# The low part of the x split moved from a VectorE subtract to a ScalarE negate plus an accumulating GpSimd-queue DMA, with the quantiser input loads interleaved in the same queue

A Trainium2 kernel in raw Bass, reviewed for correctness before it was run.

## The reference

~~~python
import numpy as np
import jax
import jax.numpy as jnp
def _softmax(x, axis=-1):
    return jax.nn.softmax(x, axis=axis)
def _gelu(x):
    return jax.nn.gelu(x, approximate=True)
def _silu(x):
    return jax.nn.silu(x)
def _sigmoid(x):
    return jax.nn.sigmoid(x)
def _layernorm(x, axis=-1, eps=1e-05):
    m = jnp.mean(x, axis=axis, keepdims=True)
    v = jnp.var(x, axis=axis, keepdims=True)
    return (x - m) / jnp.sqrt(v + eps)
def _scatter_add(tgt, idx, src, axis=0):
    return tgt.at[idx].add(src)
def _segment_sum(src, seg, n):
    return jax.ops.segment_sum(src, seg, n)
kernel_name = 'mk_adaln_ffn_d2_seqx_r4_f29fa9'
def setup_inputs(seed: int=0):
    np.random.seed(seed)
    _w = jnp.asarray
    def _rec_inputs():
        import jax
        import jax.numpy as jnp
        _rk = jax.random.key(seed)
        x = -7.109e-05 + 0.9999 * jax.random.normal(jax.random.fold_in(_rk, 1), (8, 256, 1024), jnp.float32)
        _lenS = 256 - jax.random.randint(jax.random.fold_in(_rk, 7), (8,), 0, max(1, 256 // 4) + 1, jnp.int32)
        _lenS2 = 256 - jax.random.randint(jax.random.fold_in(_rk, 8), (8,), 0, max(1, 256 // 4) + 1, jnp.int32)
        condB_thresholds = jax.random.uniform(jax.random.fold_in(_rk, 11), (8,), jnp.float32, 0.0, 1.82799)
        condB_deltas = jax.random.uniform(jax.random.fold_in(_rk, 12), (8,), jnp.float32, 0.0, 0.0232459)
        condB_zeropoints = jax.random.uniform(jax.random.fold_in(_rk, 13), (8,), jnp.float32, 0.0, 243)
        itok_B_0_2 = jax.random.randint(jax.random.fold_in(_rk, 14), (8,), 0, 3, jnp.int32)
        return (x, condB_thresholds, condB_deltas, condB_zeropoints, itok_B_0_2)
    x, condB_thresholds, condB_deltas, condB_zeropoints, itok_B_0_2 = _rec_inputs()
    def _L0_cond_setup():
        import jax, jax.numpy as jnp
        import numpy as np
        N_LEVELS = 64
        key = jax.random.key(seed)
        k1, k2, k3, k4 = jax.random.split(key, 4)
        x = jax.random.normal(k1, (4, 1024, 1024), dtype=jnp.float32)
        G = 4
        thresholds = jnp.sort(jax.random.uniform(k2, (G,), minval=0.2, maxval=3.0))[::-1].astype(jnp.float32)
        deltas = (jax.random.uniform(k3, (G,)) * 0.02 + 0.005).astype(jnp.float32)
        zero_points = jnp.round(jax.random.uniform(k4, (G,)) * (N_LEVELS - 1)).astype(jnp.float32)
        return {'x': x, 'thresholds': thresholds, 'deltas': deltas, 'zero_points': zero_points}
    _L0_cond_all = _L0_cond_setup()
    _L0_cond_in = {k: v for k, v in _L0_cond_all.items() if k in ()}
    del _L0_cond_all
    def _L0_ffn_setup():
        import jax, jax.numpy as jnp
        import numpy as np
        LORA_SCALE = 16.0 / jnp.sqrt(16.0)
        TOP_K = 2
        key = jax.random.key(seed)
        k1, k2, k3, k4 = jax.random.split(key, 4)
        B_, S, D, O, E, R = (4, 512, 1024, 1024, 4, 16)
        x = jax.random.normal(k1, (B_, S, D), dtype=jnp.float32)
        router_w = jax.random.normal(k2, (E, D), dtype=jnp.float32) * 0.02
        A = jax.random.normal(k3, (E, R, D), dtype=jnp.float32) * 0.02
        B = jax.random.normal(k4, (O,), dtype=jnp.float32)
        B = jax.random.normal(k4, (E, O, R), dtype=jnp.float32) * 0.02
        return {'x': x, 'router_w': router_w, 'A': A, 'B': B}
    _L0_ffn_all = _L0_ffn_setup()
    _L0_ffn_in = {k: v for k, v in _L0_ffn_all.items() if k in ('router_w', 'A', 'B')}
    del _L0_ffn_all
    def _L1_cond_setup():
        import jax, jax.numpy as jnp
        import numpy as np
        B, S, D_IN, D_OUT = (4, 512, 1024, 1024)
        R, NUM_LABELERS = (32, 5)
        LORA_SCALING = 16 / 32
        key = jax.random.key(seed)
        k1, k2, k3, k4, k5 = jax.random.split(key, 5)
        x = jax.random.normal(k1, (B, S, D_IN), dtype=jnp.float32)
        labeler_index = jax.random.randint(k2, (B,), 0, NUM_LABELERS, dtype=jnp.int64)
        W = jax.random.normal(k3, (D_OUT, D_IN), dtype=jnp.float32) * 0.02
        lora_A = jax.random.normal(k4, (NUM_LABELERS, D_IN, R), dtype=jnp.float32) * 0.02
        lora_B_w = jax.random.normal(k5, (D_OUT, R), dtype=jnp.float32) * 0.02
        return {'x': x, 'labeler_index': labeler_index, 'W': W, 'lora_A': lora_A, 'lora_B_w': lora_B_w}
    _L1_cond_all = _L1_cond_setup()
    _L1_cond_in = {k: v for k, v in _L1_cond_all.items() if k in ('W', 'lora_A', 'lora_B_w')}
    del _L1_cond_all
    def _L1_ffn_setup():
        import jax, jax.numpy as jnp
        import numpy as np
        B, T, D_IN, D_OUT = (8, 512, 1024, 1024)
        N_LORAS, RANK = (16, 32)
        SCALING = 1.0
        key = jax.random.key(seed)
        ks = jax.random.split(key, 8)
        std = 1.0 / D_IN ** 0.5
        x = jax.random.normal(ks[0], (B, T, D_IN), dtype=jnp.float32)
        idx = jax.random.randint(ks[1], (B,), 0, N_LORAS)
        gate = jax.nn.one_hot(idx, N_LORAS, dtype=jnp.float32)
        kernel = jax.random.normal(ks[2], (D_IN, D_OUT), dtype=jnp.float32) * std
        bias = jnp.zeros((D_OUT,), dtype=jnp.float32)
        lora_A = jax.random.normal(ks[3], (N_LORAS, RANK, D_IN), dtype=jnp.float32) * std
        lora_B = jax.random.normal(ks[4], (N_LORAS, D_OUT, RANK), dtype=jnp.float32) * 0.01
        lora_A_shared = jax.random.normal(ks[5], (RANK, D_IN), dtype=jnp.float32) * std
        lora_B_shared = jax.random.normal(ks[6], (D_OUT, RANK), dtype=jnp.float32) * 0.01
        return {'x': x, 'gate': gate, 'kernel': kernel, 'bias': bias, 'lora_A': lora_A, 'lora_B': lora_B, 'lora_A_shared': lora_A_shared, 'lora_B_shared': lora_B_shared}
    _L1_ffn_all = _L1_ffn_setup()
    _L1_ffn_in = {k: v for k, v in _L1_ffn_all.items() if k in ('gate', 'kernel', 'bias', 'lora_A', 'lora_B', 'lora_A_shared', 'lora_B_shared')}
    del _L1_ffn_all
    return {'x': x, 'condB_thresholds': condB_thresholds, 'condB_deltas': condB_deltas, 'condB_zeropoints': condB_zeropoints, 'itok_B_0_2': itok_B_0_2, 'L0_ffn_router_w': _L0_ffn_in['router_w'], 'L0_ffn_A': _L0_ffn_in['A'], 'L0_ffn_B': _L0_ffn_in['B'], 'L1_cond_W': _L1_cond_in['W'], 'L1_cond_lora_A': _L1_cond_in['lora_A'], 'L1_cond_lora_B_w': _L1_cond_in['lora_B_w'], 'L1_ffn_gate': _L1_ffn_in['gate'], 'L1_ffn_kernel': _L1_ffn_in['kernel'], 'L1_ffn_bias': _L1_ffn_in['bias'], 'L1_ffn_lora_A': _L1_ffn_in['lora_A'], 'L1_ffn_lora_B': _L1_ffn_in['lora_B'], 'L1_ffn_lora_A_shared': _L1_ffn_in['lora_A_shared'], 'L1_ffn_lora_B_shared': _L1_ffn_in['lora_B_shared']}
def reference(x, condB_thresholds, condB_deltas, condB_zeropoints, itok_B_0_2, L0_ffn_router_w, L0_ffn_A, L0_ffn_B, L1_cond_W, L1_cond_lora_A, L1_cond_lora_B_w, L1_ffn_gate, L1_ffn_kernel, L1_ffn_bias, L1_ffn_lora_A, L1_ffn_lora_B, L1_ffn_lora_A_shared, L1_ffn_lora_B_shared):
    import jax
    import jax.numpy as jnp
    def _L0_cond_ref(x, thresholds, deltas, zero_points):
        import jax, jax.numpy as jnp
        import numpy as np
        N_LEVELS = 64
        G = thresholds.shape[0]
        gi = jnp.sum(jnp.abs(x)[..., None] <= thresholds, axis=-1)
        idx = jnp.minimum(gi, G - 1)
        d = deltas[idx]
        zp = zero_points[idx]
        x_quant = jnp.clip(jnp.round(x / d) + zp, 0, N_LEVELS - 1)
        x_dequant = (x_quant - zp) * d
        return jnp.where(gi == G, jnp.float32(0), x_dequant)
    def _L0_ffn_ref(x, router_w, A, B):
        import jax, jax.numpy as jnp
        import numpy as np
        LORA_SCALE = 16.0 / jnp.sqrt(16.0)
        TOP_K = 2
        D = x.shape[-1]
        flat = x.reshape(-1, D)
        logits = flat @ router_w.T
        topk_vals, topk_idx = jax.lax.top_k(logits, TOP_K)
        sparse = jnp.full_like(logits, -jnp.inf)
        rows = jnp.arange(logits.shape[0])[:, None]
        sparse = sparse.at[rows, topk_idx].set(topk_vals)
        gates = jax.nn.softmax(sparse, axis=-1)
        mid = jnp.einsum('tf,erf->ter', flat, A)
        all_deltas = jnp.einsum('ter,eor->teo', mid, B) * LORA_SCALE
        delta = jnp.einsum('te,teo->to', gates, all_deltas)
        return delta.reshape(*x.shape[:-1], -1)
    def _L1_cond_ref(x, labeler_index, W, lora_A, lora_B_w):
        import jax, jax.numpy as jnp
        import numpy as np
        B, S, D_IN, D_OUT = (4, 512, 1024, 1024)
        R, NUM_LABELERS = (32, 5)
        LORA_SCALING = 16 / 32
        base = jnp.einsum('bsi,oi->bso', x, W)
        labelers_A = lora_A[labeler_index]
        low = jnp.einsum('bsi,bir->bsr', x, labelers_A)
        delta = jnp.einsum('bsr,or->bso', low, lora_B_w) * LORA_SCALING
        return base + delta
    def _L1_ffn_ref(x, gate, kernel, bias, lora_A, lora_B, lora_A_shared, lora_B_shared):
        import jax, jax.numpy as jnp
        import numpy as np
        B, T, D_IN, D_OUT = (8, 512, 1024, 1024)
        N_LORAS, RANK = (16, 32)
        SCALING = 1.0
        base_out = jnp.matmul(x, kernel) + bias
        b = gate.shape[0]
        x_flat = x.reshape(b, -1, x.shape[-1])
        A_eff = jnp.einsum('bn,nri->bri', gate, lora_A)
        B_eff = jnp.einsum('bn,nor->bor', gate, lora_B)
        Ax = jnp.einsum('bri,bti->btr', A_eff, x_flat)
        delta_flat = jnp.einsum('bor,btr->bto', B_eff, Ax)
        Ax_s = jnp.einsum('ri,bti->btr', lora_A_shared, x_flat)
        delta_flat = delta_flat + jnp.einsum('or,btr->bto', lora_B_shared, Ax_s)
        delta = delta_flat.reshape(x.shape[:-1] + (kernel.shape[-1],))
        return base_out + (SCALING * delta).astype(base_out.dtype)
    x = x + _L0_ffn_ref(_L0_cond_ref(x, condB_thresholds, condB_deltas, condB_zeropoints), L0_ffn_router_w, L0_ffn_A, L0_ffn_B)
    x = x + _L1_ffn_ref(_L1_cond_ref(x, itok_B_0_2, L1_cond_W, L1_cond_lora_A, L1_cond_lora_B_w), L1_ffn_gate, L1_ffn_kernel, L1_ffn_bias, L1_ffn_lora_A, L1_ffn_lora_B, L1_ffn_lora_A_shared, L1_ffn_lora_B_shared)
    return x
_drawn_inputs = setup_inputs
def setup_inputs(seed=0):
    import zlib
    import numpy as np
    out = dict(_drawn_inputs(seed))
    spreads = {'L1_ffn_bias': (0.0, 0.1)}
    factors = {'L1_cond_lora_A': 2.748,
     'L1_cond_lora_B_w': 2.745,
     'L1_ffn_lora_A': 2.753,
     'L1_ffn_lora_B': 2.755,
     'L1_ffn_lora_A_shared': 2.772,
     'L1_ffn_lora_B_shared': 2.782}
    for name, (base, spread) in spreads.items():
        noise = np.random.default_rng([zlib.crc32(name.encode()), seed]).standard_normal(out[name].shape)
        drawn = base * np.exp(spread * noise) if base else spread * noise
        out[name] = jnp.asarray(drawn.astype(out[name].dtype))
    for name, factor in factors.items():
        out[name] = (out[name] * factor).astype(out[name].dtype)
    return out
~~~

## The kernel before

This version passed the check below.

Parts that the change does not touch are left out, as marked.

~~~python
import numpy as np
import concourse.bass as bass
from concourse import mybir
F32 = mybir.dt.float32
F32R = mybir.dt.float32r
I16 = mybir.dt.int16
I32 = mybir.dt.int32
U8 = mybir.dt.uint8
ALU = mybir.AluOpType
ACT = mybir.ActivationFunctionType
AX = mybir.AxisListType.X
P = 128
BATCH = 8
TOK = 256
TT = TOK // P
D = 1024
KT = D // P
G = 8
E, R0 = 4, 16
ER = E * R0
RT = ER + E
R = 32
NL = 16
RG = P // NL
NG = R // RG
LAB = 5
HALF = D // 2
HALVES = 2
STEPS = HALVES * KT
BG = P // R
LEVELS = 63.0
TOP_K = 2.0
ZSLOTS = 4
KPARTS = 4
WARM, WARMUPS = 256, 7
LORA0 = 4.0
LORA1 = 0.5
def build(nc, a, out_t, itok):
# ... lines 39 to 45 left out
        t = nc.alloc_sbuf_tensor_at(name, shape, dt, offset=at + after)
        return t[:], at
    p_hi, _ = place("p_hi", [P, HALVES, KT, HALF], F32R)
    p_lo, p_lo_at = place("p_lo", [P, HALVES, KT, HALF], F32R)
    p_hi_at = p_lo_at - HALVES * KT * HALF * 4
    half_bytes = KT * HALF * 4
    val, val_at = place("val", [P, 4, KT, TOK], F32)
    absx, _ = place("absx", [P, KT, TOK], F32)
    level, _ = place("level", [P, 2, KT, TOK], I16)
    inside, _ = place("inside", [P, 2, KT, TOK], U8)
    xq, _ = place("xq", [P, 2, KT, TOK], F32)
    xs, xs_at = place("xs", [P, KT, TOK], F32)
    ost, ost_at = place("ost", [P, TT, D], F32)
    x_hi, x_hi_at = place("x_hi", [P, 2, KT, TOK], F32R)
    x_lo, x_lo_at = place("x_lo", [P, 2, KT, TOK], F32R)
    ub, ub_at = place("ub", [P, 2, KT, 2 * R], F32)
    tb, tb_at = place("tb", [P, 2, D], F32)
    ust, _ = place("ust", [P, 2, BATCH * R], F32)
    ab, ab_at = place("ab", [3 * R, 2, D], F32R)
    ab_raw, _ = place("ab_raw", [3 * R, 2, D], F32, val_at, 3 * KT * TOK * 4)
    ra, _ = place("ra", [P, KT, RT], F32)
    bet, bet_at = place("bet", [P, KT, 2 * ER], F32)
    mg, _ = place("mg", [P, TT, 2 * ER], F32)
    zt, zt_at = place("zt", [P, ZSLOTS, TOK], F32)
    ident, _ = place("ident", [P, P], F32R)
    ones, _ = place("ones", [P, P], F32R)
    small, _ = place("small", [P, 3 * G + BATCH + RG], F32)
    par = small[:, 0:3 * G].rearrange("p (a g) -> p a g", a=3)
    gate_rep, gsel = small[:, 3 * G:3 * G + BATCH], small[:, 3 * G + BATCH:]
    thr, _ = place("thr", [P, G], F32)
    inv, _ = place("inv", [P, G], F32)
# ... lines 77 to 96 left out
    kp_hi, _ = place("kp_hi", [P, KT, HALF], F32R, x_hi_at)
    kp_lo, _ = place("kp_lo", [P, KT, HALF], F32R, x_lo_at)
    bias_raw, _ = place("bias_raw", [P, D], F32, ab_at)
    bias, _ = place("bias", [P, D], F32R, ab_at, D * 4)
# ... lines 101 to 110 left out
    bu, _ = place("bu", [P, 2, 2 * R], F32)
    cbd, _ = place("cbd", [P, BATCH // BG, P], F32, zt_at, TOK * 4)
    bdmask, _ = place("bdmask", [P, P], F32, zt_at, P * 4)
    betp, _ = place("betp", [P, KT, 2 * ER], F32R, ost_at)
    assert arena[0] <= nc.sbuf_usable_end, (arena[0], nc.sbuf_usable_end)
    t_dram = nc.dram_tensor("t_dram", (R, BATCH, D), F32).ap()
    u_dram = nc.dram_tensor("u_dram", (BATCH, P, KT, R), F32).ap()
    bank = [nc.alloc_psum_tensor(f"bank{i}", [P, HALF], F32)[:] for i in range(8)]
# ... lines 119 to 147 left out
    afull, afree, afree_late, tfull = sem("afull"), sem("afree"), sem("afree_late"), sem("tfull")
    cfull, cbd_made = sem("cfull"), sem("cbd_made")
    kp_read = sem("kp_read")
    vfull, v_lo_made, v_made, v_copied = sem("vfull"), sem("v_lo_made"), sem("v_made"), sem("v_copied")
    bwp_padded, bwp_hi_made, bwp_made = sem("bwp_padded"), sem("bwp_hi_made"), sem("bwp_made")
    t_made = sem("t_made")
    kfull, k_sum, kp_hi_made, kp_lo_made = sem("kfull"), sem("k_sum"), sem("kp_hi_made"), sem("kp_lo_made")
    w_hi_made, w_lo_made = sem("w_hi_made"), sem("w_lo_made")
    ufull, u_made = sem("ufull"), sem("u_made")
    ofull, p_hi_made, ofree = sem("ofull"), sem("p_hi_made"), sem("ofree")
    abs_made, levels_made, raised = sem("abs_made"), sem("levels_made"), sem("raised")
    valued, begun, masked, merged = sem("valued"), sem("begun"), sem("masked"), sem("merged")
    mid_made, gate_step, gap_made, exp_made = sem("mid_made"), sem("gate_step"), sem("gap_made"), sem("exp_made")
    gates_made = sem("gates_made")
    mg_made, mgt_full, mgt_made = sem("mg_made"), sem("mgt_full"), sem("mgt_made")
    x_hi_made, x_lo_made = sem("x_hi_made"), sem("x_lo_made")
    bet_hi_made, bet_lo_made, bpfull, bp_made = sem("bet_hi_made"), sem("bet_lo_made"), sem("bpfull"), sem("bp_made")
    bp_lo_made, bp_copied = sem("bp_lo_made"), sem("bp_copied")
    mg_zeroed = sem("mg_zeroed")
    bufull, bu_made = sem("bufull"), sem("bu_made")
    zfull, zt_made = sem("zfull"), sem("zt_made")
    XPARTS = 2
    XK = KT // XPARTS
    RING = len(obank)
    CRING = len(cols)
    TILES = TT * HALVES
    AHEAD = 2
    LAGS = [(2, 4, 5, 6, 7, 9), (2, 3, 3, 4, 4, 5), (3, 4, 4, 5, 6, 8), (3, 6, 6, 7, 8, 10), (2, 5, 5, 6, 8, 9), (2, 3, 3, 3, 4, 5), (1, 2, 2, 4, 4, 5), (2, 2, 3, 3, 4, 6)]
    TAKEN = [0, 1, 0, 2, 2, 2, 1, 1, 1, 1, 1, 1, 1, 1, 1, 1, 1, 2]
    ORDER = [(c, g) for c in range(BATCH) for g in range(G)]
    SLOTS = STEPS + BATCH * KT
    LAST = STEPS + BATCH * KT - 8
# ... lines 180 to 183 left out
    GROUPS = [ORDER[starts[i]:starts[i + 1]] for i in range(SLOTS)] + [[]]
    DONE = [max([-1] + [i for i in range(SLOTS) if (c, G - 1) in GROUPS[i]]) for c in range(BATCH)]
    MID, RANK, EXP, GATE, TURN, OUT = {}, {}, {}, {}, {}, {}
# ... lines 187 to 190 left out
    OUT = {c: at for at, c in OUT.items()}
    OUT_AT = OUT
    OUT = {at: c for c, at in OUT_AT.items()}
    XAT, ZAT = (1, 3), 4
    V_AT = (4, 10)
    AB_PARTS = [(0, slice(0, D)), (1, slice(0, HALF)), (1, slice(HALF, D))]
    LOADS = STEPS - 2
    TLAG = 3
# ... lines 199 to 208 left out
    ZEND = [max(b * KT - 1, OUT_AT[b] - STEPS, 1) for b in range(BATCH)]
    CLOSE = [max(b * KT + 1, ZEND[b] + 1) for b in range(BATCH)]
    LAG = 3
    TAKE = [max(2 * q + 1, CLOSE[q // TILES]) + LAG for q in range(BATCH * TILES)]
    def slot(b, j):
        return STEPS + b * KT + j
    HOMES = [[0, 1, 2, 3]]
# ... lines 216 to 221 left out
        return HOMES[c][0 if g == 0 else 1 + (g - 1) % 3]
    def group(g):
        return slice(G - 1 - g, G - g)
    x_v, w_v, k_v = a["xt"], a["w"], a["k"]
    KO = KT // KPARTS
    with nc.allow_non_contiguous_dma(reason="rows of 1 KB and small constants"), nc.Block() as block:
        @block.gpsimd
        def _(pool):
            def quant_input(c):
                if c == 1:
                    pool.wait_ge(w_in[0], 16 * 2)
                if c >= 2:
                    pool.wait_ge(levels_made, (c - 1) * G)
                    pool.wait_ge(abs_made, c - 1)
                pool.dma_start(xq[:, c % 2], x_v[c]).then_inc(xq_in[c % 2], 16)
            for c in range(1, BATCH):
                quant_input(c)
        @block.sync
        def _(sp):
            sp.dma_start(small, a["small"]).then_inc(small_in, 16)
            sp.dma_start(itok_sb, itok).then_inc(itok_in, 16)
            for g in range(NG):
                sp.dma_start(la[:, g], a["la"][:, g]).then_inc(lora_in[g], 16)
            sp.dma_start(bw, a["bw"]).then_inc(bw_in, 16)
            sp.dma_start(ab_raw, a["ab"]).then_inc(ab_in, 16)
            sp.dma_start(wst[0], w_v[0]).then_inc(w_in[0], 16)
            for i in range(KPARTS):
                sp.dma_start(kst[:, i * KO:(i + 1) * KO], k_v[0, :, i * KO:(i + 1) * KO]).then_inc(k_part_in[i], 16)
            sp.dma_start(ident_raw, a["ident"]).then_inc(ident_in, 16)
            sp.dma_start(bdmask, a["bdmask"]).then_inc(bdmask_in, 16)
            sp.dma_start(xq[:, 0], x_v[0]).then_inc(x_first_in, 16)
            sp.dma_start(wst[1], w_v[1]).then_inc(w_in[1], 16)
            sp.wait_ge(itok_in, 16)
# ... lines 255 to 293 left out
                    for s in range(2):
                        rows(s)
                    sp.dma_start(bias_raw, a["bias"]).then_inc(bias_in, 16)
            for s in range(2):
                sp.wait_ge(u_stored[s], 16 * KT // 2)
            sp.wait_ge(w_hi_made, LOADS - 1)
            sp.wait_ge(w_lo_made, LOADS - 1)
            sp.dma_start(bet, a["bet"]).then_inc(bet_in, 16)
            sp.wait_ge(w_hi_made, LOADS)
            sp.wait_ge(w_lo_made, LOADS)
            for b in range(2):
                adapters(b)
            sp.wait_ge(ofull, STEPS)
            sp.dma_start(xs, x_v[0]).then_inc(xs_in, 16)
            def xs_load(b):
                sp.wait_ge(x_lo_made, b * XPARTS)
                sp.wait_ge(z_read, b)
                sp.dma_start(xs, x_v[b]).then_inc(xs_in, 16)
                if b + 1 < BATCH:
                    adapters(b + 1)
            xs_load(1)
            for b in range(BATCH):
                if b + 2 < BATCH:
                    xs_load(b + 2)
                for t in range(TT):
                    if b + 1 < BATCH:
                        sp.wait_ge(taken, b * TILES + (t + 1) * HALVES)
                        sp.dma_start(out_t[b, t], ost[:, t]).then_inc(out_stored[t], 16)
                    else:
                        for h in range(HALVES):
                            at = slice(h * HALF, (h + 1) * HALF)
                            sp.wait_ge(taken, b * TILES + t * HALVES + h + 1)
                            sp.dma_start(out_t[b, t, :, at], ost[:, t, at]).then_inc(out_stored[t], 16)
# ... lines 327 to 332 left out
        def _(act):
# ... lines 334 to 337 left out
            def levels(c, g):
                if g == 0 and c == 0:
                    act.wait_ge(x_first_in, 16)
                elif g == 0:
                    act.wait_ge(xq_in[c % 2], 16 * ((c + 1) // 2))
                if c * G + g >= 2:
                    act.wait_ge(raised, c * G + g - 1)
                nc.scalar.activation(level[:, g % 2], xq[:, c % 2], ACT.Copy, scale=inv[:, group(g)]).then_inc(levels_made, 1)
            def raise_levels(c, g):
                act.wait_ge(levels_made, c * G + g + 1)
                if g == 3 and c == 0:
                    act.wait_ge(ab_lo_made, len(AB_PARTS))
                if g == 3 and c:
                    act.wait_ge(mid_made, c)
                elif g >= 4:
                    act.wait_ge(merged, c * (G - 1) + g - 3)
                elif c and g < 3:
                    act.wait_ge(merged, c * (G - 1) + g - 2)
                nc.scalar.activation(val[:, turn(c, g)], level[:, g % 2], ACT.Relu, bias=shift[:, group(g)],
                                     scale=par[:, 1, group(g)]).then_inc(raised, 1)
            def quant(c, g):
                if g + 1 < G:
# ... lines 360 to 362 left out
                raise_levels(c, g)
                if c and g == 0:
                    magnitude(c)
            def weight_hi(m):
                n = step_of(m)
                act.wait_ge(w_in[side(n)], 16 * (m // 2 + 1))
                if n >= 2:
                    act.wait_ge(ofull, n - 1)
                nc.scalar.activation(w_hi[side(n)], wst[side(n)], ACT.Copy).then_inc(w_hi_made, 1)
            def kp_split(h):
                for o in range(KT):
                    act.wait_ge(k_sum, h * KT + o + 1)
                    if h == 1 and o < KT - 1:
                        act.wait_ge(kp_read, o + 1)
                    elif h == 1:
                        act.wait_ge(ofull, KT)
                    if h == 1:
                        act.wait_ge(vfull, 1)
                    nc.scalar.activation(kp_hi[:, o], kst[:, o], ACT.Copy).then_inc(kp_hi_made, 1)
            def v_lo_rows(h):
                act.wait_ge(vfull, h + 1)
                for g in range(2):
                    act.wait_ge(t_stored[g], 16)
                nc.scalar.activation(tb[R:2 * R, 0, h * HALF:(h + 1) * HALF], vbank[h][0:R], ACT.Copy, scale=LORA1).then_inc(v_lo_made, 1)
            def v_copy():
                act.wait_ge(v_made, HALVES)
                nc.scalar.activation(tb[R:2 * R, 1], tb[R:2 * R, 0], ACT.Copy).then_inc(v_copied, 1)
            def bwp_hi():
                act.wait_ge(bw_in, 16)
                nc.scalar.activation(bwp_k[:, :, R:2 * R], bw[:, :, 0:R], ACT.Copy).then_inc(bwp_hi_made, 1)
            def gate_exp(c):
                act.wait_ge(gap_made, c + 1)
                nc.scalar.activation(expo, gap, ACT.Exp).then_inc(exp_made, 1)
            def gated_out(c):
                act.wait_ge(mgt_full, c + 1)
                if c >= ZSLOTS:
                    act.wait_ge(ofull, STEPS + (c - ZSLOTS + 1) * TILES)
                nc.scalar.activation(zt[2 * R:P, c % ZSLOTS], mgbank[ER:2 * ER, 0:TOK], ACT.Copy).then_inc(mgt_made, 1)
            def x_part(c, p):
                act.wait_ge(xs_in, 16 * (c + 1))
                if c < 2:
                    act.wait_ge(ofull, STEPS)
                else:
                    act.wait_ge(x_done, c - 1)
                part = slice(p * XK, (p + 1) * XK)
                nc.scalar.activation(x_hi[:, c % 2, part], xs[:, part], ACT.Copy).then_inc(x_hi_made, 1)
            def bu_out(c):
                act.wait_ge(bufull, c + 1)
                if c >= 2:
                    act.wait_ge(zfull, c - 1)
                nc.scalar.activation(bu[2 * R:P, c % 2], zbank[ER:2 * ER, TOK:TOK + 2 * R], ACT.Copy).then_inc(bu_made, 1)
            def bp_lo_out():
                for h in range(HALVES):
                    act.wait_ge(bpfull, h + 1)
                    for g in range(2, NG):
                        act.wait_ge(t_stored[g], 16)
                    nc.scalar.activation(tb[2 * R:P, 0, h * HALF:(h + 1) * HALF], sbank[h][0:ER], ACT.Copy).then_inc(bp_lo_made, 1)
            def bp_copy():
                act.wait_ge(bp_made, HALVES)
                nc.scalar.activation(tb[2 * R:P, 1], tb[2 * R:P, 0], ACT.Copy).then_inc(bp_copied, 1)
            def bias_hi():
                act.wait_ge(bias_in, 16)
                nc.scalar.activation(bias, bias_raw, ACT.Copy).then_inc(bias_hi_made, 1)
            def out_tile(n):
                c, (t, h) = n // TILES, divmod(n % TILES, HALVES)
                act.wait_ge(ofull, STEPS + n + 1)
                if c:
                    act.wait_ge(out_stored[t], 16 * c)
                nc.scalar.activation(ost[:, t, h * HALF:(h + 1) * HALF], cols[n % CRING], ACT.Copy).then_inc(taken, 1)
            def rows_out(n):
                g, h = divmod(n, HALVES)
                act.wait_ge(tfull, n + 1)
                at = g // 2 * 2 * R
                nc.scalar.activation(tst[at:at + 2 * R, g % 2, h * HALF:(h + 1) * HALF], tbank[g % 2][h * 2 * R:(h + 1) * 2 * R],
                                     ACT.Copy).then_inc(t_made, 1)
            for m in range(KT // 4):
                act.wait_ge(afull, m + 1)
                for i in range(2):
                    last = nc.scalar.activation(
                        aefft[:, 2 * m + i].rearrange("p (b g r) -> p b g r", b=BATCH, g=NG),
                        obank[m][:, i * BATCH * R:(i + 1) * BATCH * R].rearrange("p (g r b) -> p b g r", g=NG, b=BATCH), ACT.Copy)
                last.then_inc(afree, 1)
            act.wait_ge(ab_in, 16)
            for part in AB_PARTS:
                nc.scalar.activation(ab[(slice(None),) + part], ab_raw[(slice(None),) + part], ACT.Copy).then_inc(ab_hi_made, 1)
            weight_hi(0)
            kp_split(0)
            bwp_hi()
            act.wait_ge(ident_in, 16)
            nc.scalar.activation(ident, ident_raw, ACT.Copy).then_inc(ident_made, 1)
            def u_out(n):
                act.wait_ge(ufull, n + 1)
                if n >= 2:
                    act.wait_ge(u_stored[n % 2], 16 * (n // 2))
                nc.scalar.activation(ust[:, n % 2], ubank[n], ACT.Copy).then_inc(u_made, 1)
            act.wait_ge(tables, 1)
            def p_out(n):
                act.wait_ge(ofull, n + 1)
                h, i = n // KT, tile_of(n)
                nc.scalar.activation(p_hi[:, h, i], obank[n % RING], ACT.Copy).then_inc(p_hi_made, 1)
            levels(0, 0)
            raise_levels(0, 0)
# ... lines 465 to 476 left out
            for n in range(STEPS):
                if n > 1 and n + 1 < STEPS and n + 1 not in (KT, KT + 1):
                    weight_hi(load_of(n + 1))
                if n == KT:
# ... lines 481 to 488 left out
                if n - 1 in V_AT:
                    v_lo_rows(V_AT.index(n - 1))
                if n - 3 == V_AT[1]:
                    v_copy()
                if n == STEPS - 1:
                    act.wait_ge(ofull, STEPS - 1)
                    act.wait_ge(bet_in, 16)
                    nc.scalar.activation(betp, bet, ACT.Copy).then_inc(bet_hi_made, 1)
                if n in OUT:
                    gated_out(OUT[n])
# ... lines 499 to 516 left out
            for q in range(BATCH * KT + LAG + 1):
                b, j = divmod(q, KT)
                if q - 1 in ZEND:
                    z = ZEND.index(q - 1)
                    act.wait_ge(zfull, z + 1)
                    if z >= ZSLOTS:
                        act.wait_ge(ofull, STEPS + (z - ZSLOTS + 1) * TILES)
                    nc.scalar.activation(zt[0:2 * R, z % ZSLOTS], zbank[0:2 * R, 0:TOK], ACT.Copy).then_inc(zt_made, 1)
                if q == 2:
                    bp_copy()
# ... lines 527 to 544 left out
        def _(dve):
            def value(c, g):
                dve.wait_ge(raised, c * G + g + 1)
                v = val[:, turn(c, g)]
                nc.vector.tensor_scalar(v, v, width[:, group(g)], unshift[:, group(g)], ALU.min, ALU.add).then_inc(valued, 1)
            def mask(c, g):
                if g == 1:
# ... lines 552 to 577 left out
            def weight_lo(m):
                n = step_of(m)
                dve.wait_ge(w_hi_made, m + 1)
                if n >= 2:
                    dve.wait_ge(ofull, n - 1)
                nc.vector.tensor_tensor(w_lo[side(n)], wst[side(n)], w_hi[side(n)].bitcast(F32), ALU.subtract).then_inc(w_lo_made, 1)
            def v_add(h):
                dve.wait_ge(v_lo_made, h + 1)
                row = tb[R:2 * R, 0, h * HALF:(h + 1) * HALF]
                nc.vector.scalar_tensor_tensor(row, vbank[h][R:2 * R], LORA1, row, ALU.mult, ALU.add).then_inc(v_made, 1)
            def bp_add(h):
                dve.wait_ge(bp_lo_made, h + 1)
                at = slice(h * HALF, (h + 1) * HALF)
                nc.vector.tensor_tensor(tb[2 * R:P, 0, at], sbank[h][ER:2 * ER], tb[2 * R:P, 0, at], ALU.add).then_inc(bp_made, 1)
            def k_add(h, o):
                if h:
# ... lines 594 to 596 left out
                dve.wait_ge(kfull, h * KT + o + 1)
                nc.vector.tensor_tensor(kst[:, o], kbank[h][o], kst[:, o], ALU.add).then_inc(k_sum, 1)
            def kp_lo_part(h):
                if h:
                    dve.wait_ge(vfull, 1)
                for o in range(KT):
                    dve.wait_ge(kp_hi_made, h * KT + o + 1)
                    nc.vector.tensor_tensor(kp_lo[:, o], kst[:, o], kp_hi[:, o].bitcast(F32), ALU.subtract).then_inc(kp_lo_made, 1)
            nc.vector.memset(warm, 1.0).then_inc(warm_made, 1)
            nc.vector.memset(ones.bitcast(F32), 1.0).then_inc(ones_made, 1)
# ... lines 607 to 617 left out
            GATE_STEPS = 10
# ... lines 619 to 621 left out
            def order(c):
# ... lines 623 to 634 left out
                dve.wait_ge(gate_step, n + 2)
                nc.vector.tensor_tensor(gap, lg, best.unsqueeze(2).to_broadcast([P, TT, E]), ALU.subtract).then_inc(gap_made, 1)
                dve.wait_ge(gate_step, n + 3)
                nc.vector.tensor_tensor(ties, ties, before, ALU.mult).then_inc(gate_step, 1)
                dve.wait_ge(gate_step, n + 5)
                nc.vector.tensor_tensor(beats, beats, ties, ALU.add).then_inc(gate_step, 1)
                dve.wait_ge(gate_step, n + 6)
                nc.vector.reduce_sum(rank, beats, AX).then_inc(gate_step, 1)
            def gate(c):
                n = c * GATE_STEPS
                mid = midbank[:, 0:TT * RT].rearrange("p (t m) -> p t m", t=TT)
                dve.wait_ge(exp_made, c + 1)
                dve.wait_ge(gate_step, n + 7)
                then(nc.vector.scalar_tensor_tensor(gates, rank, TOP_K, expo, ALU.is_lt, ALU.mult), n + 8)
                then(nc.vector.reduce_sum(total, gates, AX), n + 9)
                then(nc.vector.reciprocal(total, total), n + 10)
                nc.vector.scalar_tensor_tensor(gates, gates, LORA0, total.unsqueeze(2).to_broadcast([P, TT, E]),
                                               ALU.mult, ALU.mult).then_inc(gates_made, 1)
                dve.wait_ge(gates_made, c + 1)
                nc.vector.tensor_tensor(mg[:, :, ER:2 * ER].rearrange("p t (e r) -> p t e r", e=E), mid[:, :, 0:ER].rearrange("p t (e r) -> p t e r", e=E),
                                        gates.unsqueeze(3).to_broadcast([P, TT, E, R0]), ALU.mult).then_inc(mg_made, 1)
            def x_part(c, p):
                dve.wait_ge(x_hi_made, c * XPARTS + p + 1)
                part = slice(p * XK, (p + 1) * XK)
                nc.vector.tensor_tensor(x_lo[:, c % 2, part], xs[:, part], x_hi[:, c % 2, part].bitcast(F32),
                                        ALU.subtract).then_inc(x_lo_made, 1)
            for m in range(KT // 4, KT // 2):
                dve.wait_ge(afull, m + 1)
                for i in range(2):
                    last = nc.vector.tensor_copy(
                        aefft[:, 2 * m + i].rearrange("p (b g r) -> p b g r", b=BATCH, g=NG),
                        obank[m][:, i * BATCH * R:(i + 1) * BATCH * R].rearrange("p (g r b) -> p b g r", g=NG, b=BATCH))
                last.then_inc(afree_late, 1)
            def ab_lo(n):
                dve.wait_ge(ab_hi_made, n + 1)
                at = (slice(2 * R, 3 * R) if n else slice(R, 2 * R),) + AB_PARTS[n]
                nc.vector.tensor_tensor(ab[at], ab_raw[at], ab[at].bitcast(F32), ALU.subtract).then_inc(ab_lo_made, 1)
            ab_lo(0)
            ab_lo(1)
            weight_lo(0)
            for o in range(KT):
# ... lines 676 to 683 left out
            dve.wait_ge(bwp_hi_made, 1)
            nc.vector.tensor_tensor(bwp_k[:, :, 0:R], bw[:, :, 0:R], bwp_k[:, :, R:2 * R].bitcast(F32), ALU.subtract).then_inc(bwp_made, 1)
            value(0, 0)
            weight_lo(1)
# ... lines 688 to 695 left out
            def p_out(n):
                dve.wait_ge(p_hi_made, n + 1)
                h, i = n // KT, tile_of(n)
                if n < KT:
                    dve.wait_ge(tfull, n // HALVES * HALVES + HALVES)
                nc.vector.tensor_tensor(p_lo[:, h, i], obank[n % RING], p_hi[:, h, i].bitcast(F32), ALU.subtract).then_inc(ofree, 1)
            for n in range(STEPS):
                if 1 < n < KT:
                    k_add(1, n - 2)
                if n == KT:
                    k_add(1, KT - 1)
                    kp_lo_part(1)
                if n and n + 1 < STEPS and n + 1 not in (KT, KT + 1):
                    weight_lo(load_of(n + 1))
                if n:
                    p_out(n - 1)
                if n - 1 in V_AT:
                    v_add(V_AT.index(n - 1))
                if n == STEPS - 1:
                    dve.wait_ge(bet_hi_made, 1)
                    nc.vector.tensor_tensor(betp[:, :, 0:ER], bet[:, :, 0:ER], betp[:, :, ER:2 * ER].bitcast(F32), ALU.subtract).then_inc(bet_lo_made, 1)
                if n == KT - 1:
                    k_add(1, n - 1)
                for c, g in GROUPS[n]:
                    quant(c, g)
                ranks(n)
            p_out(STEPS - 1)
            for p in range(XPARTS):
                x_part(0, p)
            dve.wait_ge(bias_hi_made, 1)
            nc.vector.tensor_tensor(bias[R:2 * R], bias_raw[R:2 * R], bias[R:2 * R].bitcast(F32),
                                    ALU.subtract).then_inc(bias_made, 1)
            for b in range(BATCH):
                for j in range(KT):
                    ranks(slot(b, j))
                    for c, g in GROUPS[slot(b, j)]:
                        quant(c, g)
                    if b == 0 and j == 0:
                        for h in range(HALVES):
                            bp_add(h)
                    if b + 1 < BATCH and j - 1 in XAT:
                        x_part(b + 1, XAT.index(j - 1))
        @block.tensor
        def _(pe):
            mm = nc.tensor.matmul
            gm = gmix.rearrange("p r b -> p (r b)")
            def keep_warm(n):
                for _ in range(n):
                    mm(obank[3][:, 0:WARM], warm[:, 0:P], warm, start=True, stop=True)
            pe.wait_ge(warm_made, 1)
            keep_warm(WARMUPS)
            pe.wait_ge(gmix_made, 1)
            def k_update(h, o):
                if h == 0 and o >= len(kfirst):
                    pe.wait_ge(k_sum, o - len(kfirst) + 1)
                elif h and o == 0:
                    pe.wait_ge(ab_lo_made, len(AB_PARTS))
                    pe.wait_ge(k_sum, KT)
                elif h and o == KT - 1:
                    pe.wait_ge(k_sum, KT + o - 1)
                elif h and o < KT - 2:
                    pe.wait_ge(k_sum, KT + o)
                elif h:
# ... lines 759 to 770 left out
            for g in range(NG):
                pe.wait_ge(lora_in[g], 16)
                for o in range(KT):
                    at = o % 2 * BATCH * R + g * BATCH * RG
                    last = mm(obank[o // 2][:, at:at + BATCH * RG], la[:, g, o * P:(o + 1) * P], gm, start=True, stop=True)
                    if g == NG - 1 and o % 2:
                        last.then_inc(afull, 1)
            pe.wait_ge(bw_in, 16)
# ... lines 779 to 785 left out
            def u_product(n):
# ... lines 787 to 789 left out
                for o in range(KT):
                    if n == 0 and o == 2:
                        pe.wait_ge(ab_lo_made, 2)
                        for k in range(len(kfirst)):
# ... lines 794 to 831 left out
            def z_begin(c):
# ... lines 833 to 840 left out
                for k in range(KT):
                    last = mm(zbank[ER:2 * ER, TOK:TOK + 2 * R], bet[:, k, ER:2 * ER], ub[:, t, k], start=k == 0, stop=k == KT - 1)
                last.then_inc(bufull, 1)
                pe.wait_ge(xs_in, 16 * (c + 1))
                for k in range(KT):
                    last = mm(zbank[0:2 * R, 0:TOK], ub[:, t, k], xs[:, k], start=k == 0, stop=False)
                last.then_inc(z_read, 1)
            def z_end(c):
                pe.wait_ge(bu_made, c + 1)
                pe.wait_ge(mgt_made, c + 1)
                mm(zbank[0:2 * R, 0:TOK], bu[2 * R:P, c % 2], zt[2 * R:P, c % ZSLOTS], start=False, stop=True).then_inc(zfull, 1)
            for n in range(STEPS):
                h, i = n // KT, tile_of(n)
# ... lines 854 to 860 left out
                if n == KT - 1:
                    k_update(1, n - 1)
                if h == 0 and n in MID:
                    mid(MID[n])
                pe.wait_ge(w_lo_made, load_of(n) + 1)
                if n >= RING:
                    pe.wait_ge(ofree, n - RING + 1)
                for o in range(KT):
# ... lines 869 to 871 left out
                    mm(obank[n % RING], w_hi[side(n)][:, o], kp_lo[:, o], start=False, stop=False)
                    if o == KT - 2 and i * P // HALF == h:
                        pe.wait_ge(ident_made, 1)
                        mm(obank[n % RING][:, i * P % HALF:i * P % HALF + P], ident, ident, start=False, stop=False)
                    last = mm(obank[n % RING], w_lo[side(n)][:, o], kp_hi[:, o], start=False, stop=o == KT - 1)
                    if n == KT - 1 and o < KT - 1:
                        last.then_inc(kp_read, 1)
                    if n == KT - 1 and o == KT - 2:
                        k_update(1, n)
                last.then_inc(ofull, 1)
# ... lines 882 to 891 left out
                if n in V_AT:
                    v_product(V_AT.index(n))
                if n in MID and h:
                    mid(MID[n])
                if n in TURN:
# ... lines 897 to 901 left out
                    k = tile_of(h * KT + o)
                    pe.wait_ge(ofree, h * KT + o + 1)
                    mm(sbank[h], betp[:, k], p_hi[:, h, k], start=o == 0, stop=False)
                    last = mm(sbank[h], betp[:, k], p_lo[:, h, k], start=False, stop=o == KT - 1)
                last.then_inc(bpfull, 1)
            z_begin(0)
            def close(n):
                c, (t, h) = n // TILES, divmod(n % TILES, HALVES)
                mm(cols[n % CRING], zt[:, c % ZSLOTS, t * P:(t + 1) * P], tb[:, c % 2, h * HALF:(h + 1) * HALF],
                   start=False, stop=True).then_inc(ofull, 1)
            for q in range(BATCH * KT):
                b, j = divmod(q, KT)
                n, part = divmod(q, 2)
                s, (t, h) = b % 2, divmod(n % TILES, HALVES)
                if j == 0:
                    pe.wait_ge(x_lo_made, (b + 1) * XPARTS)
                if part == 0:
                    if n < RING:
                        pe.wait_ge(ofree, STEPS)
                    elif n < CRING:
                        pe.wait_ge(bp_made, HALVES)
                    else:
                        pe.wait_ge(taken, n - CRING + 1)
                o, at = cols[n % CRING], slice(t * P, (t + 1) * P)
                if part == 0:
                    if n == 0:
                        pe.wait_ge(ones_made, 1)
                        pe.wait_ge(bias_made, 1)
                    mm(o, ones, bias[:, h * HALF:(h + 1) * HALF], start=True, stop=False)
                for k in range(part * KT // 2, (part + 1) * KT // 2):
                    mm(o, x_hi[:, s, k, at], p_hi[:, h, k], start=False, stop=False)
                    mm(o, x_hi[:, s, k, at], p_lo[:, h, k], start=False, stop=False)
                    last = mm(o, x_lo[:, s, k, at], p_hi[:, h, k], start=False, stop=False)
                if j == KT - 1:
                    last.then_inc(x_done, 1)
                if q in ZEND:
                    z_end(ZEND.index(q))
                if q in CLOSE:
                    c = CLOSE.index(q)
                    pe.wait_ge(zt_made, c + 1)
                    pe.wait_ge(tb_in[c % 2], 16 * (c // 2 + 1))
# ... lines 943 to 947 left out
                    for m in range(c * TILES, min((c + 1) * TILES, (q + 1) // 2)):
                        close(m)
                elif part and q > CLOSE[b]:
                    close(n)
                if slot(b, j) in MID:
                    mid(MID[slot(b, j)])
                if slot(b, j) in TURN:
                    gated_turn(TURN[slot(b, j)])
                if b + 1 < BATCH and j == ZAT:
                    z_begin(b + 1)
def kernel(**inputs):
# ... lines 959 to 964 left out
    arrays = {
        "xt": c(v["x"].reshape(BATCH, TOK, KT, P).transpose(0, 3, 2, 1)),
        "small": c(np.concatenate([
            np.broadcast_to(np.concatenate([v["condB_thresholds"], v["condB_deltas"], v["condB_zeropoints"]]), (P, 3 * G)),
            np.tile(v["L1_ffn_gate"].T, (RG, 1)), (i16[:, None] // NL == np.arange(RG)[None, :]).astype(np.float32)], axis=1)),
        "ra": c(np.concatenate([v["L0_ffn_A"].reshape(ER, D), v["L0_ffn_router_w"]]).reshape(RT, KT, P).transpose(2, 1, 0)),
        "bet": c(np.tile(v["L0_ffn_B"].reshape(E, KT, P, R0).transpose(2, 1, 0, 3).reshape(P, KT, ER), (1, 1, 2))),
        "w": c(v["L1_cond_W"].reshape(KT, P, KT, P).transpose(2, 1, 0, 3)),
        "k": c(v["L1_ffn_kernel"].reshape(KT, P, HALVES, HALF).transpose(2, 1, 0, 3)),
        "ab": c(np.tile(np.stack([v["L1_ffn_lora_A_shared"], v["L1_ffn_lora_B_shared"].T], 1), (3, 1, 1))),
        "la": c(v["L1_ffn_lora_A"].transpose(1, 0, 2).reshape(NG, P, D).transpose(1, 0, 2)),
        "lb": c(v["L1_ffn_lora_B"].transpose(2, 0, 1).reshape(NG, P, D).transpose(1, 0, 2)),
        "bw": c(np.tile(v["L1_cond_lora_B_w"].reshape(KT, P, R).transpose(1, 0, 2), (1, 1, BG))),
# ... lines 978 to 986 left out
    aps = {k: nc.dram_tensor(f"{k}_in", x.shape, mybir.dt.from_np(x.dtype), kind="ExternalInput").ap() for k, x in arrays.items()}
    out_t = nc.dram_tensor("out_t", (BATCH, TT, P, D), F32, kind="ExternalOutput").ap()
    itok = aps.pop("itok")
    build(nc, aps, out_t, itok)
    r = run_bass_kernel_spmd(nc, [{f"{k}_in": x for k, x in arrays.items()}], core_ids=[0])
    return r.results[0]["out_t"].reshape(BATCH, TOK, D)
~~~

## The change

The change takes the per-batch `xs - x_hi` subtractions off VectorE. ScalarE writes `-x_hi` as plain fp32 into the bytes of `x_lo` through the alias `x_neg`. A DMA from the Pool queue then adds x from DRAM onto it, so the residual lands where TensorE reads it. `x_lo_made` now counts DMA completions in units of 16, and the Pool program interleaves the residual DMAs with the remaining `xq` prefetches.

~~~diff
--- before.py
+++ after.py
@@ -57,8 +57,9 @@
     xs, xs_at = place("xs", [P, KT, TOK], F32)
     ost, ost_at = place("ost", [P, TT, D], F32)
     x_hi, x_hi_at = place("x_hi", [P, 2, KT, TOK], F32R)
     x_lo, x_lo_at = place("x_lo", [P, 2, KT, TOK], F32R)
+    x_neg, _ = place("x_neg", [P, 2, KT, TOK], F32, x_lo_at)
     ub, ub_at = place("ub", [P, 2, KT, 2 * R], F32)
     tb, tb_at = place("tb", [P, 2, D], F32)
     ust, _ = place("ust", [P, 2, BATCH * R], F32)
     ab, ab_at = place("ab", [3 * R, 2, D], F32R)
@@ -159,9 +160,9 @@
     valued, begun, masked, merged = sem("valued"), sem("begun"), sem("masked"), sem("merged")
     mid_made, gate_step, gap_made, exp_made = sem("mid_made"), sem("gate_step"), sem("gap_made"), sem("exp_made")
     gates_made = sem("gates_made")
     mg_made, mgt_full, mgt_made = sem("mg_made"), sem("mgt_full"), sem("mgt_made")
-    x_hi_made, x_lo_made = sem("x_hi_made"), sem("x_lo_made")
+    x_neg_made, x_hi_made, x_lo_made = sem("x_neg_made"), sem("x_hi_made"), sem("x_lo_made")
     bet_hi_made, bet_lo_made, bpfull, bp_made = sem("bet_hi_made"), sem("bet_lo_made"), sem("bpfull"), sem("bp_made")
     bp_lo_made, bp_copied = sem("bp_lo_made"), sem("bp_copied")
     mg_zeroed = sem("mg_zeroed")
     bufull, bu_made = sem("bufull"), sem("bu_made")
@@ -233,10 +234,19 @@
                 if c >= 2:
                     pool.wait_ge(levels_made, (c - 1) * G)
                     pool.wait_ge(abs_made, c - 1)
                 pool.dma_start(xq[:, c % 2], x_v[c]).then_inc(xq_in[c % 2], 16)
-            for c in range(1, BATCH):
+            def x_lo_part(c, p):
+                pool.wait_ge(x_neg_made, c * XPARTS + p + 1)
+                part = slice(p * XK, (p + 1) * XK)
+                pool.dma_start(x_neg[:, c % 2, part], x_v[c][:, part], accum_op=ALU.add).then_inc(x_lo_made, 16)
+            for c in range(1, 4):
                 quant_input(c)
+            for c in range(BATCH):
+                for p in range(XPARTS):
+                    x_lo_part(c, p)
+                if c + 4 < BATCH:
+                    quant_input(c + 4)
         @block.sync
         def _(sp):
             sp.dma_start(small, a["small"]).then_inc(small_in, 16)
             sp.dma_start(itok_sb, itok).then_inc(itok_in, 16)
@@ -305,9 +315,9 @@
                 adapters(b)
             sp.wait_ge(ofull, STEPS)
             sp.dma_start(xs, x_v[0]).then_inc(xs_in, 16)
             def xs_load(b):
-                sp.wait_ge(x_lo_made, b * XPARTS)
+                sp.wait_ge(x_lo_made, 16 * b * XPARTS)
                 sp.wait_ge(z_read, b)
                 sp.dma_start(xs, x_v[b]).then_inc(xs_in, 16)
                 if b + 1 < BATCH:
                     adapters(b + 1)
@@ -405,8 +415,10 @@
                 else:
                     act.wait_ge(x_done, c - 1)
                 part = slice(p * XK, (p + 1) * XK)
                 nc.scalar.activation(x_hi[:, c % 2, part], xs[:, part], ACT.Copy).then_inc(x_hi_made, 1)
+                act.wait_ge(x_hi_made, c * XPARTS + p + 1)
+                nc.scalar.activation(x_neg[:, c % 2, part], x_hi[:, c % 2, part].bitcast(F32), ACT.Copy, scale=-1.0).then_inc(x_neg_made, 1)
             def bu_out(c):
                 act.wait_ge(bufull, c + 1)
                 if c >= 2:
                     act.wait_ge(zfull, c - 1)
@@ -652,13 +664,8 @@
                                                ALU.mult, ALU.mult).then_inc(gates_made, 1)
                 dve.wait_ge(gates_made, c + 1)
                 nc.vector.tensor_tensor(mg[:, :, ER:2 * ER].rearrange("p t (e r) -> p t e r", e=E), mid[:, :, 0:ER].rearrange("p t (e r) -> p t e r", e=E),
                                         gates.unsqueeze(3).to_broadcast([P, TT, E, R0]), ALU.mult).then_inc(mg_made, 1)
-            def x_part(c, p):
-                dve.wait_ge(x_hi_made, c * XPARTS + p + 1)
-                part = slice(p * XK, (p + 1) * XK)
-                nc.vector.tensor_tensor(x_lo[:, c % 2, part], xs[:, part], x_hi[:, c % 2, part].bitcast(F32),
-                                        ALU.subtract).then_inc(x_lo_made, 1)
             for m in range(KT // 4, KT // 2):
                 dve.wait_ge(afull, m + 1)
                 for i in range(2):
                     last = nc.vector.tensor_copy(
@@ -719,10 +726,8 @@
                 for c, g in GROUPS[n]:
                     quant(c, g)
                 ranks(n)
             p_out(STEPS - 1)
-            for p in range(XPARTS):
-                x_part(0, p)
             dve.wait_ge(bias_hi_made, 1)
             nc.vector.tensor_tensor(bias[R:2 * R], bias_raw[R:2 * R], bias[R:2 * R].bitcast(F32),
                                     ALU.subtract).then_inc(bias_made, 1)
             for b in range(BATCH):
@@ -732,10 +737,8 @@
                         quant(c, g)
                     if b == 0 and j == 0:
                         for h in range(HALVES):
                             bp_add(h)
-                    if b + 1 < BATCH and j - 1 in XAT:
-                        x_part(b + 1, XAT.index(j - 1))
         @block.tensor
         def _(pe):
             mm = nc.tensor.matmul
             gm = gmix.rearrange("p r b -> p (r b)")
@@ -913,9 +916,9 @@
                 b, j = divmod(q, KT)
                 n, part = divmod(q, 2)
                 s, (t, h) = b % 2, divmod(n % TILES, HALVES)
                 if j == 0:
-                    pe.wait_ge(x_lo_made, (b + 1) * XPARTS)
+                    pe.wait_ge(x_lo_made, 16 * (b + 1) * XPARTS)
                 if part == 0:
                     if n < RING:
                         pe.wait_ge(ofree, STEPS)
                     elif n < CRING:
~~~

## The check

The check is the build for the chip, then a run in the instruction-level simulator with its race detector on. The run must end, and the outputs must be finite and agree with the reference within bounds. The ways it can end:

A. it passes
B. a data race: two accesses to the same memory (SBUF, PSUM or DRAM) that nothing orders, a PSUM bank conflict among them
C. a semaphore race: a wait that different increments can meet, or an increment or clear that is not ordered with a wait and can change what the wait sees
D. deadlock or hang: instructions wait on each other for ever, whether the build finds the cycle, the simulator stops, or the run times out
E. NaN or inf turns up in an output or on the way
F. wrong values: finite, but they differ from the reference by more than the check allows
G. a read of memory that was never written or still holds another tile's data, or an access out of bounds
H. the build refuses the kernel: no space, an operand or instruction that the hardware rules do not allow, or a check of the builder such as low-precision accumulation
I. the chip stops the program with an error

## The review, before the run

**Aliased bytes.** `x_neg` has the same shape and address as `x_lo`. ScalarE writes it after `ofull >= STEPS` (c < 2, when `kp_lo` is dead) or after `x_done >= c-1`. The last `x_lo` matmul of batch c-2 posts `x_done`, so every read of that half is finished. `act.wait_ge(x_hi_made, ...)` covers the same-engine read of `x_hi`. Pool waits for `x_neg_made` before the DMA, and TensorE waits for `16 * (b + 1) * XPARTS`. Safe.

**Semaphore counts.** There are two DMAs of 16 per batch, 32 in all, and every visible wait is a multiple of 32. Batch c+1 cannot post early. Its `x_neg` needs `xs_in`, and `xs_load(c+1)` waits for `16 * (c+1) * XPARTS`. No partial count can be mistaken.

**`xs` reuse.** `x_lo_made` still implies that ScalarE's reads are done, and `z_read` covers TensorE. Safe.

**DMA legality.** The Trainium skill's DMA page allows accumulate only from GpSimd, and that is the queue used. Both sides are fp32 of [128, 4, 256], so nothing is cast.

**Numerics.** x - x_hi is exact in fp32, and the residual is short enough for float32r. The remaining build doubt is a check on who produces a float32r operand. `ones.bitcast(F32)` shows only that a plain fp32 memset is accepted.

**Pool program order.** This is the place that deserves the least trust. Before, the `xq` loads were alone on this queue. Write Qn for `quant_input(n)` and Ln for both parts of `x_lo_part(n)`. The order is now Q1 Q2 Q3, L0 Q4, L1 Q5, L2 Q6, L3 Q7, L4 and so on. A blocked Q stops every later L.

- Q7 waits for `levels_made >= 48`, so ScalarE must have run `levels(5, 7)`. With one level of look-ahead, that happens in the quant of group index 46.
- L4 stands behind Q7. `xs_load(5)` waits for `x_lo_made >= 160`, which is L0 to L4 complete.
- ScalarE's `x_part(5, 0)` waits for `xs_in >= 96`, which is that load. From `XAT = (1, 3)` and VectorE's old `j - 1 in XAT`, ScalarE runs it at b = 4, j = 1, slot 49.

So ScalarE must issue `levels(5, 7)` before slot 49's `x_part`. Otherwise ScalarE waits for SP, SP for Pool's DMA, Pool for ScalarE, and nothing moves.

**Pace of the groups.** `TAKEN` places 20 of the 64 groups in 18 slots. If the other 44 all go into the slots up to `LAST` = 72, that is about 0.81 per slot, or 9.8 slots per batch against TensorE's 8. An even spread of those 44, rounded down, puts index 46 in slot 51. The `+ [[]]` on `GROUPS` suggests that ScalarE runs ahead of VectorE; one slot ahead makes it 50. That is after 49, and the cycle closes.

The earlier trips escape with shrinking margin. By the same estimate (one slot ahead):

| Load | ScalarE slot of the needed `levels` | Slot of the `x_part` that depends on it |
|---|---|---|
| Q5 | 30 | `x_part(3,0)`, 33 |
| Q6 | 40 | `x_part(4,0)`, 41 |
| Q7 | 50 | `x_part(5,0)`, 49 |

TensorE also stops at slot 48, on `x_lo_made >= 160`. `gated_out(4)` at about slot 51 would then hang on it too.

The exact `starts` formula and ScalarE's look-ahead are in lines left out. Rounding up, or running two slots ahead, could bring the two to the same slot or save the run. Issuing Q7 after L4 would have cleared this. In the old version VectorE produced `x_lo`, independent of this queue.

**Removed VectorE waits.** The visible `bp_add`, bias and gate steps keep waits of their own, and no order visibly leaned on `x_part`.

A 0.27, B 0.03, C 0.02, D 0.57, E 0.01, F 0.02, G 0.01, H 0.06, I 0.01

Forecast: D

## The result

The version read memory that it had not written, or went out of bounds.

~~~text
RuntimeError: Attempt to read data for sbuf tensor x_lo_59 (id: 16) accessed memory that's potentially conflicting with
  - x_neg_60 (line 46, 
~~~

## The repair

A later version passed the same check. Against the failing version:

~~~diff
--- before.py
+++ after.py
@@ -52,19 +52,18 @@
     val, val_at = place("val", [P, 4, KT, TOK], F32)
     absx, _ = place("absx", [P, KT, TOK], F32)
     level, _ = place("level", [P, 2, KT, TOK], I16)
     inside, _ = place("inside", [P, 2, KT, TOK], U8)
     xq, _ = place("xq", [P, 2, KT, TOK], F32)
     xs, xs_at = place("xs", [P, KT, TOK], F32)
     ost, ost_at = place("ost", [P, TT, D], F32)
     x_hi, x_hi_at = place("x_hi", [P, 2, KT, TOK], F32R)
     x_lo, x_lo_at = place("x_lo", [P, 2, KT, TOK], F32R)
-    x_neg, _ = place("x_neg", [P, 2, KT, TOK], F32, x_lo_at)
     ub, ub_at = place("ub", [P, 2, KT, 2 * R], F32)
     tb, tb_at = place("tb", [P, 2, D], F32)
     ust, _ = place("ust", [P, 2, BATCH * R], F32)
     ab, ab_at = place("ab", [3 * R, 2, D], F32R)
     ab_raw, _ = place("ab_raw", [3 * R, 2, D], F32, val_at, 3 * KT * TOK * 4)
     ra, _ = place("ra", [P, KT, RT], F32)
     bet, bet_at = place("bet", [P, KT, 2 * ER], F32)
     mg, _ = place("mg", [P, TT, 2 * ER], F32)
     zt, zt_at = place("zt", [P, ZSLOTS, TOK], F32)
@@ -232,19 +231,19 @@
                 if c == 1:
                     pool.wait_ge(w_in[0], 16 * 2)
                 if c >= 2:
                     pool.wait_ge(levels_made, (c - 1) * G)
                     pool.wait_ge(abs_made, c - 1)
                 pool.dma_start(xq[:, c % 2], x_v[c]).then_inc(xq_in[c % 2], 16)
             def x_lo_part(c, p):
                 pool.wait_ge(x_neg_made, c * XPARTS + p + 1)
                 part = slice(p * XK, (p + 1) * XK)
-                pool.dma_start(x_neg[:, c % 2, part], x_v[c][:, part], accum_op=ALU.add).then_inc(x_lo_made, 16)
+                pool.dma_start(x_lo[:, c % 2, part], x_v[c][:, part], accum_op=ALU.add).then_inc(x_lo_made, 16)
             for c in range(1, 4):
                 quant_input(c)
             for c in range(BATCH):
                 for p in range(XPARTS):
                     x_lo_part(c, p)
                 if c + 4 < BATCH:
                     quant_input(c + 4)
         @block.sync
         def _(sp):
@@ -411,19 +410,19 @@
             def x_part(c, p):
                 act.wait_ge(xs_in, 16 * (c + 1))
                 if c < 2:
                     act.wait_ge(ofull, STEPS)
                 else:
                     act.wait_ge(x_done, c - 1)
                 part = slice(p * XK, (p + 1) * XK)
                 nc.scalar.activation(x_hi[:, c % 2, part], xs[:, part], ACT.Copy).then_inc(x_hi_made, 1)
                 act.wait_ge(x_hi_made, c * XPARTS + p + 1)
-                nc.scalar.activation(x_neg[:, c % 2, part], x_hi[:, c % 2, part].bitcast(F32), ACT.Copy, scale=-1.0).then_inc(x_neg_made, 1)
+                nc.scalar.activation(x_lo[:, c % 2, part], x_hi[:, c % 2, part].bitcast(F32), ACT.Copy, scale=-1.0).then_inc(x_neg_made, 1)
             def bu_out(c):
                 act.wait_ge(bufull, c + 1)
                 if c >= 2:
                     act.wait_ge(zfull, c - 1)
                 nc.scalar.activation(bu[2 * R:P, c % 2], zbank[ER:2 * ER, TOK:TOK + 2 * R], ACT.Copy).then_inc(bu_made, 1)
             def bp_lo_out():
                 for h in range(HALVES):
                     act.wait_ge(bpfull, h + 1)
                     for g in range(2, NG):
~~~

## Which parts matter

Each of these was run through the same check:

- only the part of the repair at lines 241 to 241 (from `pool.dma_start(x_neg[:, c % 2, part], x_v[c][:, part], accum_op=ALU.ad`) of the failing version: read memory that it had not written, or went out of bounds, as before
- only the part of the repair at lines 420 to 420 (from `nc.scalar.activation(x_neg[:, c % 2, part], x_hi[:, c % 2, part].bitca`) of the failing version: read memory that it had not written, or went out of bounds ("RuntimeError: Attempt to read data for sbuf tensor x_neg_60 (id: 17) accessed memory that's potentially conflicting with /   - x_lo_59 (line 46, ")
- the repair without its part at lines 61 to 61 (from `x_neg, _ = place("x_neg", [P, 2, KT, TOK], F32, x_lo_at)`) of the failing version: passed the check

## Why

**The fault.** The change declares a second tensor over the bytes of `x_lo`: `x_neg, _ = place("x_neg", [P, 2, KT, TOK], F32, x_lo_at)`. It then fills those bytes under one name and reads them under the other.

1. ScalarE writes `x_neg[:, c % 2, part]` with `scale=-1.0`.
2. The Pool queue's DMA reads and rewrites the same bytes, again as `x_neg`, with `accum_op=ALU.add`.
3. TensorE waits for `x_lo_made` and reads `x_lo[:, s, k, at]` in `mm(o, x_lo[:, s, k, at], p_hi[:, h, k], start=False, stop=False)`.

No visible line writes `x_lo` any more, because the VectorE subtract that did so was deleted. To the simulator the bytes belong to `x_neg`, so a read as `x_lo` is refused. The message says this: a read of `x_lo_59` accessed memory conflicting with `x_neg_60`.

Its "line 46" is the `nc.alloc_sbuf_tensor_at` call inside `place`, the first line after the omitted lines 39 to 45. It names the allocation helper, not an access. The matmul is the only visible reader of `x_lo`. The first in code order is at q = 0, although the message names no trip.

Semaphores play no part. The bytes are written, and `16 * (b + 1) * XPARTS` orders the read after both DMAs.

**What cures it.** Two lines of the repair work, and only together: the DMA and the activation both take `x_lo` as destination.

- With only the DMA line repaired, the run fails as before. ScalarE still writes `x_neg`, and the accumulate must read its destination, now called `x_lo`. That the accumulate is the refused reader there is an inference.
- With only the activation repaired, the message turns round: a read of `x_neg_60` conflicts with `x_lo_59`. The accumulate is the only visible reader of `x_neg`, so its destination read counts as a read.
- With both lines repaired and the declaration kept, the check passes. Deleting `x_neg` is tidying. In that run the unused overlay did no harm.

The addresses, the engines, the waits and the counts stay the same. The repair gives write, accumulate and read one owner, which is all the simulator asked for. One thing besides the name changes: the activation and the DMA now have a float32r destination instead of fp32. The passing run shows that this is accepted and accurate enough.

**What has nothing to do with it.** The Pool order, with `quant_input(c + 4)` behind the residual DMAs, is the same in the passing version. So are the `x_lo_made` counts in units of 16 and the removed VectorE `x_part`. None of them had to change.

**Not settled.** No run shows whether plain fp32 writes into these bytes, read as float32r under one name, would also pass. A view such as `x_lo[...].bitcast(F32)` for both writers is not run. The message is cut off after "line 46, ".

## On a chip

Probably only the checker objects. The Trainium skill's SBUF page says that an operand is a start address and steps, and by the code both names have the same address and shape, with `x_lo_made` ordering the read after the DMAs. Whether fp32 bits written as `x_neg` and read as float32r give the same accuracy on a chip is not run.

## The review in hindsight

The review found the overlay and closed it too early: "`x_neg` has the same shape and address as `x_lo`", then "Safe." It proved the order of the accesses and took that to be enough. It did not ask under which name the bytes were last written.

The code showed this. After the deleted `x_part`, no visible line writes `x_lo`, while the matmul still reads it. The other overlays that can be followed in the visible lines, such as `kp_lo` at `x_lo_at`, `betp` at `ost_at` and `bias` at `ab_at`, are written and read under their own names. `x_neg` is the exception. The review cited `ones.bitcast(F32)` for its doubt about float32r producers; that line is a memset through a view of one tensor, so it says nothing about a second allocation.

The forecast cycle through Q7 is refuted. The passing version keeps the same Pool order and the same waits, so the slot estimate of 50 against 49 did not hold. The review did say that the `starts` formula and the look-ahead were not visible.

Its points on semaphore counts, `xs` reuse and the legality of the accumulate are consistent with the passing run, whose DMA destination is float32r.

## What to carry to other kernels

When a change places a second tensor over an existing one, list each write and each read of those bytes by tensor name. In these runs the simulator refused a read under a name other than the one that last wrote the bytes, although semaphores ordered the two. Count the destination of an accumulating DMA as a read too: repairing only one of the two writers did not remove the refusal. The overlay that stayed declared but was never accessed did no harm in the check.
